# A change to a kernel

A Trainium2 kernel in raw Bass. Each change is traced through the code before it is run; then its result is given, and at the end why.

## The inputs

From the reference program:

~~~python
kernel_name = 'mk_seq_postln_d4_jaxref_r8_ce08e7'
~~~

The reference program's inputs, by name, type and shape:

~~~text
L0_attn_x: float32 [4, 1024, 128]
L0_attn_W_in: float32 [128, 128]
L0_attn_W_router: float32 [4, 128]
L0_attn_W_kv: float32 [256, 128]
L0_attn_W_beta: float32 [128, 128]
L0_attn_b_beta: float32 [4, 32]
L0_attn_W_q: float32 [32, 128]
L0_attn_W_out: float32 [128, 32]
L0_ffn_cn_w1: float32 [128, 128]
L0_ffn_cn_b1: float32 [128]
L0_ffn_cn_w2: float32 [128, 64]
L0_ffn_cn_b2: float32 [64]
L0_ffn_cn_w3: float32 [64, 32]
L0_ffn_cn_b3: float32 [32]
L0_ffn_cn_w4: float32 [32, 1]
L0_ffn_cn_b4: float32 [1]
L0_ffn_gc_w1: float32 [128, 64]
L0_ffn_gc_b1: float32 [64]
L0_ffn_gc_w2: float32 [64, 32]
L0_ffn_gc_b2: float32 [32]
L0_ffn_gc_w3: float32 [32, 1]
L0_ffn_gc_b3: float32 [1]
L0_ffn_adaptive_range: float32 [1]
L1_attn_pre_norm_w: float32 [128]
L1_attn_conv_w: float32 [128, 1, 4]
L1_attn_conv_b: float32 [128]
L1_attn_w_a: float32 [128, 128]
L1_attn_w_i: float32 [128, 128]
L1_attn_w_v: float32 [128, 128]
L1_attn_out_proj_w: float32 [128, 128]
L1_attn_decay_bias: float32 [128]
L1_attn_ffn_norm_w: float32 [128]
L1_attn_w_gate_up: float32 [1024, 128]
L1_attn_w_down: float32 [128, 512]
L1_ffn_weights: float32 [128, 128]
L1_ffn_scale: float32 [128]
L1_ffn_bias: float32 [128]
L2_attn_W_in: float32 [128, 136]
L2_attn_b_in: float32 [136]
L2_attn_W_g: float32 [136, 8]
L2_attn_b_g: float32 [8]
L2_attn_W_out: float32 [136, 128]
L2_attn_b_out: float32 [128]
L2_ffn_w_gate: float32 [352, 128]
L2_ffn_w_up: float32 [352, 128]
L2_ffn_w_down: float32 [128, 352]
L3_attn_ln1_w: float32 [2, 128]
L3_attn_ln2_w: float32 [2, 128]
L3_attn_x_maa: float32 [2, 128]
L3_attn_w_maa: float32 [2, 128]
L3_attn_k_maa: float32 [2, 128]
L3_attn_v_maa: float32 [2, 128]
L3_attn_r_maa: float32 [2, 128]
L3_attn_g_maa: float32 [2, 128]
L3_attn_tm_w1: float32 [2, 128, 160]
L3_attn_tm_w2: float32 [2, 5, 32, 128]
L3_attn_td_w1: float32 [2, 128, 64]
L3_attn_td_w2: float32 [2, 64, 128]
L3_attn_time_decay: float32 [2, 2, 64]
L3_attn_time_first: float32 [2, 2, 64]
L3_attn_Wr: float32 [2, 128, 128]
L3_attn_Wk: float32 [2, 128, 128]
L3_attn_Wv: float32 [2, 128, 128]
L3_attn_Wo: float32 [2, 128, 128]
L3_attn_Wg: float32 [2, 128, 128]
L3_attn_gn_w: float32 [2, 128]
L3_attn_gn_b: float32 [2, 128]
L3_attn_ck_maa: float32 [2, 128]
L3_attn_cr_maa: float32 [2, 128]
L3_attn_cWk: float32 [2, 128, 384]
L3_attn_cWv: float32 [2, 384, 128]
L3_attn_cWr: float32 [2, 128, 128]
L3_attn_ln_out_w: float32 [128]
L3_ffn_Wqkv: float32 [6, 128, 3072]
L3_ffn_q_scale: float32 [6, 64]
L3_ffn_k_scale: float32 [6, 64]
L3_ffn_Wo: float32 [6, 1024, 128]
L3_ffn_ln_g: float32 [6, 128]
L3_ffn_ln_b: float32 [6, 128]
L3_ffn_W1: float32 [6, 128, 682]
L3_ffn_b1: float32 [6, 682]
L3_ffn_W2: float32 [6, 341, 128]
L3_ffn_b2: float32 [6, 128]
~~~

## The kernel

This version passes the check below. Parts that the changes do not touch are left out, as marked.

~~~python
from contextlib import ExitStack
import numpy as np
import concourse.bass as bass
import concourse.mybir as mybir
F32 = mybir.dt.float32
U32 = mybir.dt.uint32
ALU = mybir.AluOpType
ACT = mybir.ActivationFunctionType
AX = mybir.AxisListType.X
P = 128
BATCH, SEQ = 4, 1024
TOK = BATCH * SEQ
TILE = 512
# ... lines 14 to 18 left out
        self.at = {}
# ... lines 20 to 24 left out
        self.name, self.eng, self.sems, self.known, self.found = name, eng, sems, known, found
        self.layer, self.n, self.loops = None, 0, {}
    def enter(self, layer, bias=0):
        self.layer, self.n = layer, bias
# ... lines 29 to 35 left out
        self.found.at[key] = (self.layer, self.name, tuple(self.loops), self.n)
    def did(self, label=None):
        self.n += 1
        if label is not None:
            self.name_last(*(label if isinstance(label, tuple) else (label,)))
        return self.sems[self.layer, self.name], 1
    def loaded(self, label=None):
        self.n += 15
        return self.did(label)[0], 16
    def last(self):
        return self._value(self.layer, self.name, tuple(self.loops), self.n, 0, None)
    def after(self, *label, back=0, of=None, layer=None):
        key = (layer or self.layer, *label)
        if self.known is None:
            return self.sems[layer or self.layer, self.name], 1
        return self._value(*self.known.at[key], back, of)
# ... lines 52 to 59 left out
        value = n
# ... lines 61 to 78 left out
        at = self.fori.__enter__()
# ... lines 80 to 93 left out
BLK, NST = 4, 32
STEPS = 32
PARTS = 1
NB = BLK // PARTS
HALF = NB * NST
# ... lines 99 to 101 left out
QBLK, HID = 16, 352
# ... lines 103 to 127 left out
    at, n = {}, 0
    for name, a in parts.items():
        at[name] = (n, a.shape[1], a.shape[0])
# ... lines 131 to 181 left out
        self.phase, self.per_turn, self.filled, self.drained = phase, per_turn, 0, 0
class Core:
    def __init__(self, nc, ctx, ins, out, places, known, found, layers):
# ... lines 185 to 189 left out
        self.sems["setup", "sync_steps"] = ctx.enter_context(nc.semaphore("sync_steps"))
# ... lines 191 to 201 left out
        self.small = sb("small", [P, 2048])
        self.small2 = sb("small2", [P, 512])
        self.half = ctx.enter_context(nc.sbuf_tensor("constants_bf16", [P, P + 2 * 4 * 64], mybir.dt.bfloat16))
        self.heads = sb("heads", [P, 160])
        ps = ctx.enter_context(nc.psum_tensor("banks", [P, BANKS, TILE], F32))
        self.bank = [ps[:, n, :] for n in range(BANKS)]
# ... lines 208 to 211 left out
        at, n, rows = self.const_at[name]
        return self.const[0:rows, at:at + n]
    def w(self, layer, name, a=0, n=None):
        at, m, rows = self.w_at[layer][name]
# ... lines 216 to 233 left out
    def product(self, e, ring, pairs, rows=P, cols=TILE, implied=False):
        bank, label = self.fill(e, ring, implied)
# ... lines 236 to 238 left out
    def norm_pe(self, e, tag, src, sq, ready, centre=True, mean="mean"):
# ... lines 240 to 246 left out
    def norm_act(self, e, tag, src, sq, ready, eps, centre=True):
# ... lines 248 to 262 left out
    def norm_dve(self, e, tag, src, sq, dst, ready, scale=None, centre=True):
# ... lines 264 to 280 left out
    def begin(self, e, layer, bias=0):
        before = "setup" if layer == self.layers[0] else self.layers[self.layers.index(layer) - 1]
# ... lines 283 to 289 left out
    bank, label = core.drain(e, core.to_dve)
# ... lines 291 to 294 left out
    st = core.b[7]
    cut = lambda a, n: st[:, a:a + n]
# ... lines 297 to 333 left out
    logit_bank, out_bank = [core.bank[5], core.bank[6]], core.bank[4]
    def values(s, label):
        for h in range(PARTS):
            mm = nc.tensor.matmul(core.bank[s % 2 * 2 + h][:, 0:HALF], u["xrep"][:, s, :], w("wv", h * HALF, HALF),
                                  start=True, stop=False, skip_group_check=True)
        mm.then_inc(*e.did(label))
    def logits(g, m):
        bank = logit_bank[g % 2]
# ... lines 342 to 416 left out
        bank, label = core.drain(e, core.to_act)
# ... lines 418 to 424 left out
        bank, label = core.drain(e, core.to_act)
# ... lines 426 to 430 left out
    def repeat_x(g, start, label, turn=None):
# ... lines 432 to 484 left out
    for row in (0, 32, 64):
# ... lines 486 to 488 left out
        bank, label = core.drain(e, core.to_dve)
# ... lines 490 to 492 left out
        bank, label = core.drain(e, core.to_dve)
        nc.vector.tensor_copy(u["lg"][:, tok(t)], bank).then_inc(*e.did(label))
    for h in range(2):
        bank, label = core.drain(e, core.to_dve)
# ... lines 497 to 499 left out
    chain = lambda: dve.wait_ge(*e.last())
# ... lines 501 to 503 left out
    row = [u["sq"][:, n * SEQ:(n + 1) * SEQ] for n in range(BLK)]
# ... lines 505 to 559 left out
    cut = lambda a, h: a[:, h * HALF:(h + 1) * HALF].rearrange("p (n i) -> p n i", n=NB)
    with e.turns("time", SEQ // STEPS) as turn:
        at = bass.ds(turn * STEPS, STEPS)
# ... lines 563 to 604 left out
        bank, label = core.drain(e, core.to_dve)
# ... lines 606 to 610 left out
        bank, label = core.drain(e, core.to_dve)
# ... lines 612 to 615 left out
        bank, label = core.drain(e, core.to_dve)
        nc.vector.reciprocal(u["lg"][:, tok(t)], bank).then_inc(*e.did(label))
    for t in range(TILES):
        sq = u["sq"][:, tok(t)]
# ... lines 620 to 682 left out
    for n, (rows, bias, func) in enumerate([(64, "gc_b1", ACT.Gelu), (32, "gc_b2", ACT.Gelu), (P, "gc_b3", ACT.Sigmoid)]):
        bank, label = core.drain(e, core.to_act)
# ... lines 685 to 688 left out
        for n, (rows, bias, func) in enumerate([(P, "cn_b1", ACT.Gelu), (64, "cn_b2", ACT.Gelu),
                                                (32, "cn_b3", ACT.Gelu), (P, "cn_b4", ACT.Sigmoid)]):
# ... lines 691 to 702 left out
    chain = lambda: dve.wait_ge(*e.last())
# ... lines 704 to 770 left out
        bank, label = core.drain(e, core.to_act)
# ... lines 772 to 776 left out
        bank, label = core.drain(e, core.to_act)
# ... lines 778 to 797 left out
    chain = lambda: dve.wait_ge(*e.last())
# ... lines 799 to 803 left out
        at = s * SEQ
# ... lines 805 to 824 left out
        bank, label = core.drain(e, core.to_dve)
# ... lines 826 to 869 left out
        bank, label = core.drain(e, core.to_dve)
# ... lines 871 to 874 left out
        bank, label = core.drain(e, core.to_dve)
# ... lines 876 to 906 left out
    chain = lambda: dve.wait_ge(*e.last())
# ... lines 908 to 912 left out
        bank, label = core.drain(e, core.to_dve)
        nc.vector.tensor_scalar(b[0][:, tok(t)], bank, w("scale"), w("bias"), ALU.mult, ALU.add).then_inc(
            *e.did(label))
# ... lines 916 to 944 left out
        bank, label = core.drain(e, core.to_act)
        nc.scalar.activation(b[0][:, tok(t)], bank, ACT.Identity, bias=w("bin_e")).then_inc(*e.did(label))
        bank, label = core.drain(e, core.to_act)
# ... lines 948 to 950 left out
        bank, label = core.drain(e, core.to_act)
# ... lines 952 to 958 left out
    chain = lambda: dve.wait_ge(*e.last())
# ... lines 960 to 970 left out
        bank, label = core.drain(e, core.to_dve)
# ... lines 972 to 977 left out
SLOT = 2048
def round_fp4(core, e, tag, mag, sign, out, other, n, weights_of_sign=True):
    nc, sm = core.nc, core.small
    tt, ts, stt = nc.vector.tensor_tensor, nc.vector.tensor_scalar, nc.vector.scalar_tensor_tensor
    chain = lambda: e.eng.wait_ge(*e.last())
    k = n // QBLK
    scale, inverse = sm[:, 0:k], sm[:, 1024:1024 + k]
# ... lines 985 to 1015 left out
    half = lambda a, g: a[:, g % 2 * SLOT:g % 2 * SLOT + SLOT]
    return dict(
        wq=b[8], gate_t=b[7][:, 0:HID], up_t=b[7][:, HID:2 * HID], down_t=b[7][:, 2 * HID:2 * HID + 3 * P],
# ... lines 1019 to 1022 left out
WCOLS = [("gate", 0), ("up", 3 * P), ("down", 6 * P)]
# ... lines 1024 to 1029 left out
        bank, label = core.fill(e, core.to_act)
# ... lines 1031 to 1036 left out
        bank, label = core.fill(e, core.to_dve)
        for k, (a, m) in enumerate(KC):
            mm = nc.tensor.transpose(bank[:, a:a + m], u["wq"][0:m, WCOLS[n][1] + k * P:WCOLS[n][1] + (k + 1) * P],
                                     ident[0:m, 0:m])
        mm.then_inc(*e.did(label))
    bank, label = core.fill(e, core.to_dve)
    for k, (a, m) in enumerate(KC):
        mm = nc.tensor.transpose(bank[0:m, k * P:(k + 1) * P], u["wq"][:, 6 * P + a:6 * P + a + m], ident)
# ... lines 1045 to 1053 left out
    def up(g):
        pe.wait_ge(*e.after("xq_t", g))
        for j in range(4):
            a = g * TILE + j * P
            core.product(e, core.to_act, [(u["xq_t"][:, a:a + P], u["gate_t"])], cols=HID)
            core.product(e, core.to_dve, [(u["xq_t"][:, a:a + P], u["up_t"])], cols=HID)
# ... lines 1060 to 1077 left out
    for w, at, n in [("gate", 0, 3 * P), ("up", 3 * P, 3 * P), ("down", 6 * P, HID)]:
# ... lines 1079 to 1082 left out
        bank, label = core.drain(e, core.to_act)
# ... lines 1084 to 1121 left out
        cut = slice(g * SEQ, (g + 1) * SEQ)
# ... lines 1123 to 1125 left out
        bank, label = core.drain(e, core.to_dve)
# ... lines 1127 to 1134 left out
        bank, label = core.drain(e, core.to_dve)
# ... lines 1136 to 1145 left out
        bank, label = core.drain(e, core.to_dve)
# ... lines 1147 to 1159 left out
RL, HS, WC = 2, 64, 16
# ... lines 1161 to 1327 left out
def rwkv_vector(core, e):
# ... lines 1329 to 1332 left out
    chain = lambda: dve.wait_ge(*e.last())
# ... lines 1334 to 1345 left out
    for r in range(RL):
# ... lines 1347 to 1366 left out
        C, X, R, K, V, OUT, T = b[0], b[6], b[2], b[3], b[4], b[1], b[7]
# ... lines 1368 to 1505 left out
DEPTH, HEADS, HEAD, WIN = 6, 16, 64, 32
GROUPS = HEADS // 4
SUBS = TILE // P
HALVES = SEQ // TILE
QUARTERS, QTOK = 4, SEQ // 4
# ... lines 1511 to 1514 left out
SLOTS = 12
STREAMS = ("moved", "xs", "xs2", "wk", "wq", "vo", "ffn", "keys_out", "keys_in", "queries_out", "queries_in",
           "pair0", "pair1", "fold0", "fold1")
def local_shapes():
    f = np.float32
    half = np.arange(0, HEAD, 2, dtype=f)
# ... lines 1521 to 1524 left out
    scale = np.power(base[None], (t[:, None] - SEQ // 2) / f(WIN // 2)).astype(f)
    cos, sin, inv = np.cos(freqs), np.sin(freqs), f(1) / scale
# ... lines 1527 to 1535 left out
def local_layout(i):
    out = {"qk": [], "vo": [], "ffn": [], "scale": []}
    n = HEADS * HEAD
    for d in range(DEPTH):
        g = lambda k: i["L3_ffn_" + k][d]
        qkv = g("Wqkv")
        units = lambda a: a.reshape(P, GROUPS, 4, 2, 32).transpose(0, 1, 3, 2, 4).reshape(P, -1)
# ... lines 1543 to 1546 left out
        for side, at in (("a", 0), ("gate", INNER)):
            w["b1" + side] = rows_of(col(g("b1")[at:at + INNER]))
        out["ffn"].append(w)
        half = lambda k, u: np.tile(col(g(k)[32 * u:32 * u + 32]), (4, 1))
# ... lines 1551 to 1556 left out
class Work:
    def __init__(self, banks):
        self.banks, self.filled = banks, 0
    def place(self, e, *name):
        order = (e.known or e.found).order[e.layer]
        return self.banks[order.index(name) % len(self.banks)] if name in order else self.banks[0]
    def fill(self, e, *name):
# ... lines 1564 to 1566 left out
        if e.known is not None:
# ... lines 1568 to 1570 left out
            elif e.loops:
                again = max(m for m in range(len(order)) if m % n == k % n)
                e.eng.wait_ge(*e.after("freed", *order[again], back=1))
        return self.banks[k % n]
def local_buffers(core):
    b = core.b
    cut = lambda a, at, n: a[:, at:at + n]
    units = lambda a, n: a.rearrange("p (g u t) -> p g u t", u=2, t=n)
# ... lines 1579 to 1585 stand in the diff
        prob=[cut(b[5], n * 1024, 1024).rearrange("p (c k) -> p c k", c=HEADS) for n in range(2)],
# ... lines 1587 to 1603 stand in the diff
def earlier(f):
    return (f - 1, {}) if f else (QUARTERS - 1, {"back": 1})
def ffn_w(core, name, a=0, n=None):
    at, m, rows = core.w_at["ffn"][name]
    return core.wbuf[1][0:rows, at + a:at + (m if n is None else a + n)]
def shifted_load(sp, dst, Z, start, n, first):
    skip = 1 if first else 0
# ... lines 1611 to 1613 left out
def entry_sync(core, e):
    sp, u, d_ = e.eng, local_buffers(core), core.dram
# ... lines 1616 to 1618 left out
    st = core.streams(e)
# ... lines 1620 to 1649 left out
def hold(core, e, sem, value):
    e.eng.wait_ge(sem, value)
    if e.loops:
        e.eng.sem_inc(core.sems["setup", "sync_steps"], 1)
def norms_out_in(core, st, sp, e, name, f):
    u, n = local_buffers(core), NAMES.index(name)
    kind = ("keys", "queries")[n]
    pf, kw = earlier(f)
    hold(core, e, *e.after("inverse", f, name))
    if e.layer == "local":
        hold(core, e, *e.after(kind + "_in", pf, **kw))
    scratch = core.dram["norms"][16 * n:16 * n + 16, :]
    sp.dma_start(scratch, u["inverse"][n][0:P:8, :]).then_inc(*st[kind + "_out"].loaded((kind + "_out", f)))
    hold(core, e, *st[kind + "_out"].after(kind + "_out", f))
    if e.layer == "local":
        hold(core, e, *e.after("scaled", pf, name, GROUPS - 1, **kw))
    for r in range(4):
        src = scratch.rearrange("(g r) t -> r g t", r=4)[r].unsqueeze(0).broadcast_to([32, GROUPS, QTOK])
        sp.dma_start(u["norms"][32 * r:32 * r + 32, n], src).then_inc(
            *st[kind + "_in"].loaded((kind + "_in", f) if r == 3 else None))
def local_sync(core, e):
    sp, u, d_ = e.eng, local_buffers(core), core.dram
# ... lines 1672 to 1675 left out
    st = core.streams(e)
    for s in st.values():
        s.enter("local", bias=4096)
    with e.turns("turn", TURNS, also=st.values()) as turn:
        for f in range(QUARTERS):
            slot = (f + 2) % 4
            if f == 2:
                hold(core, e, *e.after("ffn_added", 1, back=1))
            hold(core, e, *e.after("value", slot, 1, 3, **({"back": 1} if f < 2 else {})))
            start = ((turn if f < 2 else turn + 1) % BATCH) * SEQ + slot * QTOK
# ... lines 1686 to 1691 stand in the diff
                top, low = shifted_load(sp, u["xs2"], u["Z"], ((turn + 3) % BATCH) * SEQ, SEQ, True)
                top.then_inc(*st["xs2"].loaded())
                low.then_inc(*st["xs2"].loaded("xs2"))
# ... lines 1695 to 1709 stand in the diff
                sp.dma_start(core.b[3][:, 2048:4096], d_["vo"][vrow, :]).then_inc(*st["vo"].loaded("vo"))
    for s in st.values():
        s.leave()
    e.leave()
def exit_sync(core, e):
    sp, u, d_ = e.eng, local_buffers(core), core.dram
    for sem, n in e.everything("local"):
        sp.wait_ge(sem, n)
    e.enter("exit")
    st = core.streams(e)
# ... lines 1720 to 1731 left out
class LocalTensor:
    def __init__(self, core, e):
        self.core, self.e, self.nc, self.pe, self.u = core, e, core.nc, e.eng, local_buffers(core)
        core.work.filled = 0
    def project(self, f, name, g):
        e, pe, u, a = self.e, self.pe, self.u, (f + 1) % QUARTERS
        if g == 0 and e.layer == "local":
            if name == "K":
                pf, kw = earlier(f)
                pe.wait_ge(*e.after("xs", pf, **kw))
            if f == 3:
                pe.wait_ge(*e.after("w" + name.lower()))
        elif g == 0:
            pe.wait_ge(*e.after("xs"))
            pe.wait_ge(*e.after("cleared"))
            pe.wait_ge(*e.after("w" + name.lower()))
        bank = self.core.work.fill(e, f, name, g)
        for n in range(2):
            mm = self.nc.tensor.matmul(bank[:, n * QTOK:(n + 1) * QTOK], u["w" + name.lower()][:, (2 * g + n) * P:(2 * g + n + 1) * P],
                                       u["xs"][:, a * QTOK:(a + 1) * QTOK], start=True, stop=True)
        mm.then_inc(*e.did(("filled", f, name, g)))
    def sums(self, f, name):
        e, pe, u = self.e, self.pe, self.u
        bank = self.core.work.fill(e, f, name, "sums")
        pe.wait_ge(*e.after("squares", f, name, GROUPS - 1))
        for n in range(2):
            for g in range(GROUPS):
                mm = self.nc.tensor.matmul(bank[32 * g:32 * g + 32, 0:QTOK], self.core.c("spread"),
# ... lines 1760 to 1766 stand in the diff
            pe.wait_ge(*e.after("scaled", pf, "Q", GROUPS - 1, **kw))
        pe.wait_ge(*(e.after("lowered", f, 0) if jj else e.after("lowered", pf, 1, **kw)))
        n = SUBS * 2 * WIN
        lo = P + (n if f == 0 and jj == 0 else 0)
        for bank in u["score_banks"]:
# ... lines 1772 to 1836 stand in the diff
        mm.then_inc(*e.did(("back", f)))
    def mean(self, h):
        e, pe = self.e, self.pe
        bank = self.core.work.fill(e, "mean", h)
        if h == 0:
            pe.wait_ge(*e.after("xs2"))
            if e.layer == "local":
                pe.wait_ge(*e.after("cleared", back=1))
# ... lines 1845 to 1848 left out
        bank = self.core.work.fill(e, "variance", h)
# ... lines 1850 to 1852 left out
    def up(self, h, k):
        e, pe = self.e, self.pe
        a, n = IC[k]
        if k == 0:
            pe.wait_ge(*e.after("normed", h))
        for side, at in (("gate", INNER + a), ("a", a)):
            bank = self.core.work.fill(e, side, h, k)
            self.nc.tensor.matmul(bank[0:n], ffn_w(self.core, "w1", at, n), self.u["normed"][h], start=True,
                                  stop=True).then_inc(*e.did(("filled", side, h, k)))
    def down(self, h):
# ... lines 1863 to 1865 left out
        for k, (a, n) in enumerate(IC):
            mm = self.nc.tensor.matmul(bank, ffn_w(self.core, "w2", k * P, P)[0:n], self.u["gated"][k][0:n],
                                       start=k == 0, stop=k == len(IC) - 1)
        mm.then_inc(*e.did(("filled", "down", h)))
def entry_tensor(core, e):
# ... lines 1871 to 1876 left out
    for d in range(DEPTH):
        e.eng.wait_ge(*e.after("pair", d))
        for c in range(4):
            if d:
                e.eng.wait_ge(*e.after("fold", d - 1, c))
            for g in range(GROUPS):
                head = 4 * g + (c - 2 * (g // 2)) % 4
                rows, at = slice(head % 2 * HEAD, (head % 2 + 1) * HEAD), head // 2 * P
                mm = core.nc.tensor.matmul(core.bank[3 + c][:, g * P:(g + 1) * P], u["pairs"][d % 2][rows, at:at + P],
# ... lines 1886 to 1905 left out
def entry_vector(core, e):
# ... lines 1907 to 1909 left out
    n = SUBS * 2 * WIN
    for name, at, m in (("ident", 0, P), ("mask", P, n), ("mask_first", P + n, n)):
        nc.vector.tensor_copy(core.half[:, at:at + m], core.c(name)).then_inc(*e.did())
    table = u["scales"].rearrange("p (d c) -> p d c", c=6)
    for c in (2, 5):
# ... lines 1915 to 1921 stand in the diff
    dve.wait_ge(*e.last())
    dve.wait_ge(*e.after("tables"))
    for name in NAMES:
        for g in range(GROUPS):
            v.rope(3, name, g)
        v.guard(3, name)
    for d in range(DEPTH):
        for c in (1, 3):
            dve.wait_ge(*e.after("pairs", d, c))
# ... lines 1931 to 1936 left out
def entry_pool(core, e):
# ... lines 1938 to 1943 left out
    for name in NAMES:
        for g in range(GROUPS):
            p.scale(3, name, g)
    e.leave()
def local_tensor(core, e):
    core.begin(e, "local", bias=4096)
# ... lines 1950 to 1978 stand in the diff
            if f >= 2:
                t.down(f - 2)
    e.leave()
class LocalScalar:
    def __init__(self, core, e):
        self.core, self.e, self.nc, self.act, self.u = core, e, core.nc, e.eng, local_buffers(core)
    def square(self, f, name, g):
        e, act, u = self.e, self.act, self.u
        act.wait_ge(*e.after("filled", f, name, g))
        if name == "Q":
            act.wait_ge(*e.after("filled", f, "K", "sums"))
        elif e.layer == "local":
            pf, kw = earlier(f)
            act.wait_ge(*e.after("filled", pf, "Q", "sums", **kw))
        self.nc.scalar.activation(u["sq"][g], self.core.work.place(e, f, name, g), ACT.Square).then_inc(
            *e.did(("squares", f, name, g)))
    def inverse(self, f, name):
        e, act, n = self.e, self.act, NAMES.index(name)
        r = self.u["inverse"][n]
        act.wait_ge(*e.after("guarded", f, name))
        self.nc.scalar.activation(r, r, ACT.Ln, scale=(1.0, 1.0 / 64)[n]).then_inc(*e.did())
        act.wait_ge(*e.last())
        self.nc.scalar.activation(r, r, ACT.Exp, scale=-0.5).then_inc(*e.did(("inverse", f, name)))
    def exps(self, f, jj):
        e, act = self.e, self.act
# ... lines 2004 to 2023 stand in the diff
        e, act = self.e, self.act
        act.wait_ge(*e.after("centred", h))
        self.nc.scalar.activation(self.u["fsq"][h], self.u["xs2"][:, tok(h)], ACT.Square).then_inc(
            *e.did(("fsquares", h)))
    def ffn_inverse(self, h):
        e, act = self.e, self.act
        act.wait_ge(*e.after("filled", "variance", h))
        self.nc.scalar.activation(self.u["fsq"][h], self.core.work.place(e, "variance", h), ACT.Ln,
                                  bias=self.core.c("eps5")).then_inc(*e.did(("freed", "variance", h)))
        act.wait_ge(*e.last())
        self.nc.scalar.activation(self.u["fsq"][h], self.u["fsq"][h], ACT.Exp, scale=-0.5).then_inc(
            *e.did(("frstd", h)))
    def gelus(self, h, ks):
        e, act = self.e, self.act
        self.nc.scalar.preload_act_table(ACT.Gelu)
        for k in ks:
            n = IC[k][1]
            act.wait_ge(*e.after("filled", "gate", h, k))
            if e.layer == "local" and h == 0:
                act.wait_ge(*e.after("gated", 1, k, back=1))
            elif h:
                act.wait_ge(*e.after("gated", 0, k))
            self.nc.scalar.activation(self.u["gelu"][k][0:n], self.core.work.place(e, "gate", h, k)[0:n], ACT.Gelu,
                                      bias=ffn_w(self.core, "b1gate", k, 1)[0:n]).then_inc(*e.did(("freed", "gate", h, k)))
        self.nc.scalar.preload_act_table_set(LN_EXP)
def local_scalar(core, e):
    core.begin(e, "local", bias=4096)
    a = LocalScalar(core, e)
# ... lines 2052 to 2080 stand in the diff
        self.core, self.e, self.nc, self.dve, self.u = core, e, core.nc, e.eng, local_buffers(core)
    def chain(self):
        self.dve.wait_ge(*self.e.last())
    def rope(self, f, name, g):
        e, dve, u, n = self.e, self.dve, self.u, NAMES.index(name)
        p, a, bank = 4 * n + g, (f + 1) % QUARTERS, self.core.work.place(e, f, name, g)
        m, stt = u["m"][p % 4], self.nc.vector.scalar_tensor_tensor
        dve.wait_ge(*e.after("squares", f, name, g))
        if name == "Q":
            dve.wait_ge(*e.after("turned_pair", f, "K", g))
        elif e.layer == "local":
            pf, kw = earlier(f)
            dve.wait_ge(*e.after("turned_pair", pf, "Q", g, **kw))
        at = slice(a * QTOK, (a + 1) * QTOK)
        cos, sin = u["table"][2 - 2 * n][:, at], u["table"][3 - 2 * n][:, at]
# ... lines 2096 to 2102 left out
    def guard(self, f, name):
        e, dve, n = self.e, self.dve, NAMES.index(name)
        dve.wait_ge(*e.after("filled", f, name, "sums"))
        if e.layer == "local":
            pf, kw = earlier(f)
            dve.wait_ge(*e.after(("keys", "queries")[n] + "_out", pf, **kw))
        self.nc.vector.tensor_scalar(self.u["inverse"][n], self.core.work.place(e, f, name, "sums")[:, 0:QTOK], 1e-24, None,
                                     ALU.max).then_inc(*e.did(("freed", f, name, "sums")))
        e.name_last("guarded", f, name)
    def lower(self, f, jj):
        e, dve, u = self.e, self.dve, self.u
        top, prob = u["top"][jj], u["prob"][jj]
        dve.wait_ge(*e.after("scored", f, jj))
        banks = [bank.rearrange("p (h k) -> p h k", h=8) for bank in u["score_banks"]]
        for b, bank in enumerate(banks):
            self.nc.vector.tensor_reduce(top[:, 8 * b:8 * b + 8], bank, AX, ALU.max).then_inc(*e.did())
        self.chain()
        for b, bank in enumerate(banks):
            self.nc.vector.tensor_tensor(prob[:, 8 * b:8 * b + 8, :], bank,
                                         top[:, 8 * b:8 * b + 8].unsqueeze(2).broadcast_to([P, 8, 2 * WIN]),
                                         ALU.subtract).then_inc(*e.did())
        e.name_last("lowered", f, jj)
    def normalise(self, f, jj):
        e, dve, u = self.e, self.dve, self.u
        p, total = u["prob"][jj], u["total"][jj]
        dve.wait_ge(*e.after("exp", f, jj))
        self.nc.vector.tensor_reduce(total, p, AX, ALU.add).then_inc(*e.did())
        self.chain()
        self.nc.vector.reciprocal(total, total).then_inc(*e.did())
        self.chain()
# ... lines 2133 to 2140 stand in the diff
        e, dve, u = self.e, self.dve, self.u
        dve.wait_ge(*e.after("back", f))
        dve.wait_ge(*e.last())
        y = u["Z"][:, bass.ds(start, QTOK)]
        self.nc.vector.tensor_tensor(y, y, u["out_bank"][:, 2 * P:4 * P], ALU.add).then_inc(*e.did(("added", f)))
    def centre(self, h):
        e, dve = self.e, self.dve
        xf = self.u["xs2"][:, tok(h)]
        dve.wait_ge(*e.after("filled", "mean", h))
        self.nc.vector.tensor_tensor(xf, xf, self.core.work.place(e, "mean", h), ALU.subtract).then_inc(
# ... lines 2151 to 2164 left out
    def gate(self, h, k):
        e, dve, n = self.e, self.dve, IC[k][1]
        dve.wait_ge(*e.after("freed", "gate", h, k))
        dve.wait_ge(*e.after("filled", "a", h, k))
        if h:
            dve.wait_ge(*e.after("filled", "down", 0))
        elif e.layer == "local":
            dve.wait_ge(*e.after("filled", "down", 1, back=1))
        self.nc.vector.scalar_tensor_tensor(self.u["gated"][k][0:n], self.core.work.place(e, "a", h, k)[0:n],
                                            ffn_w(self.core, "b1a", k, 1)[0:n], self.u["gelu"][k][0:n], ALU.add,
                                            ALU.mult).then_inc(*e.did(("freed", "a", h, k)))
        e.name_last("gated", h, k)
    def ffn_add(self, h, start):
        e, dve = self.e, self.dve
        dve.wait_ge(*e.after("filled", "down", h))
        dve.wait_ge(*e.last())
# ... lines 2181 to 2184 left out
def local_vector(core, e):
    core.begin(e, "local", bias=4096)
    v = LocalVector(core, e)
    with e.turns("turn", TURNS) as turn:
# ... lines 2189 to 2227 stand in the diff
        pool.wait_ge(*e.after("freed", f, name, g))
# ... lines 2229 to 2243 stand in the diff
        e, pool, u, a = self.e, self.pool, self.u, (f + 1) % QUARTERS
        if a == QUARTERS - 1:
            return
        pool.wait_ge(*e.after("keys_in", f))
        pool.wait_ge(*e.last())
# ... lines 2249 to 2276 stand in the diff
    for h in range(HALVES):
        t.variance(h)
    for h in range(HALVES):
        for k in range(len(IC)):
            t.up(h, k)
# ... lines 2282 to 2284 left out
    core.norm_pe(e, "ln", core.b[1], core.b[2], ("y",))
    e.leave()
def exit_scalar(core, e):
# ... lines 2288 to 2293 stand in the diff
        a.ffn_inverse(h)
    for h in range(HALVES):
        a.gelus(h, range(3))
# ... lines 2297 to 2382 left out
def build(make, layers=LAYERS):
    found = Counts()
    program(*make(), None, found, layers)
    last = make()
# ... lines 2387 to 2392 left out
def run_layers(inputs, layers, bacc, launch):
# ... lines 2394 to 2396 left out
    local = local_layout(i)
# ... lines 2398 to 2415 left out
~~~

## The check

Each version is built for the chip and then run in the instruction-level simulator with its race detector on. The run must end, and the outputs must be finite and agree with the reference within bounds. A version can fail by a data race, a semaphore race, a deadlock, NaN or inf, wrong values, a read of memory that it has not written, or a refusal by the build. The simulator fills memory that was never written with NaN and refuses most reads of bytes that still belong to an earlier tile.

## Change 1, to the kernel above

~~~diff
--- before.py
+++ after.py
@@ -1579,7 +1579,7 @@
     even = core.wbuf[0]
     return dict(
         Z=b[8], Q=[units(cut(b[1], n * 2048, 2048), QTOK) for n in range(2)],
-        K=[units(cut(b[2], n * 2048, 2048), QTOK) for n in range(2)],
+        K=[units(cut(a, 0, 2304), WIN + QTOK) for a in (b[2], b[0])],
         norms=cut(b[3], 0, 2048).rearrange("p (n g t) -> p n g t", n=2, t=QTOK),
         vo=cut(b[3], 2048, 2048).rearrange("p (r c) -> p r c", r=4),
         table=[cut(b[4], n * SEQ, SEQ) for n in range(4)],
@@ -1587,17 +1587,16 @@
         probT=[cut(b[5], (2 + n) * 1024, 1024).rearrange("p (c w q) -> p c w q", c=HEADS, w=2) for n in range(2)],
         slots=[cut(b[6], n * TILE, TILE) for n in range(8)] + [cut(b[7], n * TILE, TILE) for n in range(4)],
         wk=cut(b[7], 2048, 1024), wq=cut(b[7], 3072, 1024),
-        m=[cut(b[0], n * 1024, 1024) for n in range(2)] + [cut(core.small, n * 1024, 1024) for n in range(2)],
-        sq=[cut(b[0], 2048 + n * TILE, TILE) for n in range(4)],
+        m=[cut(a, 2304, 1024) for a in (b[2], b[0])] + [cut(core.small, n * 1024, 1024) for n in range(2)],
+        sq=[cut(a, 3328, TILE) for a in (b[2], b[0])] + [cut(even, 3584 + n * TILE, TILE) for n in range(2)],
         xs=cut(core.x, 0, SEQ), xs2=cut(core.x, SEQ, SEQ),
         fsq=[cut(core.x, 2 * SEQ + n * TILE, TILE) for n in range(2)],
         normed=[cut(core.x, 3 * SEQ + n * TILE, TILE) for n in range(2)],
         gelu=[cut(even, n * TILE, TILE) for n in range(3)], gated=[cut(even, 1536 + n * TILE, TILE) for n in range(3)],
-        inverse=[cut(even, 3072 + n * QTOK, QTOK) for n in range(2)], attention=cut(even, 3584, QTOK),
-        before=[units(cut(core.small2, n * 256, 256), WIN) for n in range(2)],
+        inverse=[cut(even, 3072 + n * QTOK, QTOK) for n in range(2)], attention=cut(b[2], 3840, QTOK),
         top=[cut(core.heads, 32 * n, 16) for n in range(2)], total=[cut(core.heads, 32 * n + 16, 16) for n in range(2)],
         scales=cut(core.heads, 64, 42), scale=cut(core.heads, 106, 6),
-        pairs=[cut(b[6], n * 2048, 2048) for n in range(2)], folded=[cut(b[5], n * 2048, 2048) for n in range(2)],
+        pairs=[cut(b[6], n * 2048, 2048) for n in range(2)], folded=[cut(b[1], 2048, 2048), cut(b[5], 0, 2048)],
         score_banks=core.bank[3:5], value_banks=core.bank[5:7], out_bank=core.bank[7],
     )
 NAMES = ("K", "Q")
@@ -1686,6 +1685,15 @@
             top, low = shifted_load(sp, u["xs"][:, slot * QTOK:(slot + 1) * QTOK], u["Z"], start, QTOK, slot == 0)
             top.then_inc(*st["xs"].loaded())
             low.then_inc(*st["xs"].loaded(("xs", f)))
+            norms_out_in(core, st, sp, e, "K", f)
+            row = bass.ds(((turn + 1) // BATCH) * P, P)
+            if f == 2:
+                hold(core, e, *e.after("filled", f, "K", 3))
+                sp.dma_start(u["wk"], d_["qk"][row, 0:1024]).then_inc(*st["wk"].loaded("wk"))
+            norms_out_in(core, st, sp, e, "Q", f)
+            if f == 2:
+                hold(core, e, *e.after("filled", f, "Q", 3))
+                sp.dma_start(u["wq"], d_["qk"][row, 1024:2048]).then_inc(*st["wq"].loaded("wq"))
             if f == 0:
                 hold(core, e, *e.after("added", 0))
                 hold(core, e, *e.after("ffn_added", 1, back=1))
@@ -1695,15 +1703,6 @@
                 width = core.wsize["ffn"]
                 sp.dma_start(core.wbuf[1][:, 0:width], d_["ffn"][bass.ds(((turn + 3) // BATCH) * P, P), :]).then_inc(
                     *st["ffn"].loaded("ffn"))
-            norms_out_in(core, st, sp, e, "K", f)
-            row = bass.ds(((turn + 1) // BATCH) * P, P)
-            if f == 2:
-                hold(core, e, *e.after("filled", f, "K", 3))
-                sp.dma_start(u["wk"], d_["qk"][row, 0:1024]).then_inc(*st["wk"].loaded("wk"))
-            norms_out_in(core, st, sp, e, "Q", f)
-            if f == 2:
-                hold(core, e, *e.after("filled", f, "Q", 3))
-                sp.dma_start(u["wq"], d_["qk"][row, 1024:2048]).then_inc(*st["wq"].loaded("wq"))
             if f == 3:
                 hold(core, e, *e.after("value", 3, 1, 3))
                 vrow = bass.ds((((turn + 1) % TURNS) // BATCH) * P, P)
@@ -1760,7 +1759,7 @@
                                            u["sq"][g][:, n * QTOK:(n + 1) * QTOK], start=n == 0, stop=n == 1,
                                            skip_group_check=True)
         mm.then_inc(*e.did(("filled", f, name, "sums")))
-    def scores(self, f, jj):
+    def score_masks(self, f, jj):
         e, pe, u, nc, core = self.e, self.pe, self.u, self.nc, self.core
         pf, kw = earlier(f)
         if jj == 0:
@@ -1772,65 +1771,62 @@
             nc.tensor.matmul(bank.rearrange("p (g k) -> p g k", g=2), core.half[:, 0:P],
                              core.half[:, lo:lo + n].unsqueeze(1).broadcast_to([P, 2, n]), start=True, stop=False,
                              skip_group_check=True)
+    def score(self, f, jj, win):
+        e, u = self.e, self.u
         place = [bank.rearrange("p (g w k) -> p g w k", g=2, k=2 * WIN) for bank in u["score_banks"]]
-        Q, K, last_keys = u["Q"][f % 2], u["K"][f % 2], u["before"][(f + 1) % 2]
-        for win in range(4):
-            at = jj * P + win * WIN
-            for gi in range(2):
-                for half in range(2):
-                    kw = dict(start=False, stop=half == 1, skip_group_check=True)
-                    for b in range(2):
-                        g = 2 * b + gi
-                        for r in range(4):
-                            rows, c = slice(32 * r, 32 * r + 32), (r + 2 * b) % 4
-                            q, out = Q[rows, g, half, at:at + WIN], place[b][32 * c:32 * c + 32, gi, win, :]
-                            if at:
-                                mm = nc.tensor.matmul(out, q, K[rows, g, half, at - WIN:at + WIN], **kw)
-                                continue
-                            if f:
-                                nc.tensor.matmul(out[:, 0:WIN], q, last_keys[rows, g, half, :], **kw)
-                            mm = nc.tensor.matmul(out[:, WIN:], q, K[rows, g, half, 0:WIN], **kw)
-        mm.then_inc(*e.did(("scored", f, jj)))
-    def values(self, f, jj):
+        Q, K = u["Q"][f % 2], u["K"][f % 2]
+        at = jj * P + win * WIN
+        skip = 0 if f or at else WIN
+        for gi in range(2):
+            for half in range(2):
+                for b in range(2):
+                    g = 2 * b + gi
+                    for r in range(4):
+                        rows, c = slice(32 * r, 32 * r + 32), (r + 2 * b) % 4
+                        mm = self.nc.tensor.matmul(place[b][32 * c:32 * c + 32, gi, win, skip:], Q[rows, g, half, at:at + WIN],
+                                                   K[rows, g, half, at + skip:at + 2 * WIN], start=False, stop=half == 1,
+                                                   skip_group_check=True)
+        if win == 3:
+            mm.then_inc(*e.did(("scored", f, jj)))
+    def value(self, f, jj, win):
         e, pe, u = self.e, self.pe, self.u
-        if f == 0 and jj == 0:
+        if f == 0 and jj == 0 and win == 0:
             pe.wait_ge(*e.after("vo", back=1))
-        for win in range(4):
-            at = (2 * f + jj) * P + win * WIN
-            if win >= 2:
-                pe.wait_ge(*e.after("kept", f, jj, win - 2))
-            elif jj:
-                pe.wait_ge(*e.after("kept", f, 0, win + 2))
-            else:
-                pf, kw = earlier(f)
-                pe.wait_ge(*e.after("kept", pf, 1, win + 2, **kw))
-            bank = u["value_banks"][win % 2]
-            for c in range(4):
-                mm = self.nc.tensor.matmul(bank[32 * c:32 * c + 32, :], u["xs"][:, at:at + WIN], u["vo"][:, c],
-                                           start=True, stop=True)
-            mm.then_inc(*e.did(("value", f, jj, win)))
-    def attend(self, f, jj):
+        at = (2 * f + jj) * P + win * WIN
+        if win >= 2:
+            pe.wait_ge(*e.after("kept", f, jj, win - 2))
+        elif jj:
+            pe.wait_ge(*e.after("kept", f, 0, win + 2))
+        else:
+            pf, kw = earlier(f)
+            pe.wait_ge(*e.after("kept", pf, 1, win + 2, **kw))
+        bank = u["value_banks"][win % 2]
+        for c in range(4):
+            mm = self.nc.tensor.matmul(bank[32 * c:32 * c + 32, :], u["xs"][:, at:at + WIN], u["vo"][:, c],
+                                       start=True, stop=True)
+        mm.then_inc(*e.did(("value", f, jj, win)))
+    def attend(self, q, jj):
         e, pe, u = self.e, self.pe, self.u
-        pe.wait_ge(*e.after("turned", f, jj))
-        pe.wait_ge(*e.after("kept", f, jj, 3))
-        if jj == 0:
-            pe.wait_ge(*e.after("added", f))
+        if e.layer == "local":
+            kw = {"back": 1} if jj and q == QUARTERS - 1 else {}
+            pe.wait_ge(*e.after("turned", q, jj, **kw))
+            pe.wait_ge(*e.after("kept", q, jj, 3, **kw))
+            if jj == 0:
+                pe.wait_ge(*e.after("added", q))
         terms = [(n, g) for n in range(2) for g in range(GROUPS)]
         for n, g in terms:
             for win in range(4):
-                k = (2 * f + jj) * 4 + win
+                k = (2 * q + jj) * 4 + win
                 if k + n > 0:
                     mm = self.nc.tensor.matmul(u["out_bank"][32 * win:32 * win + 32, jj * P:(jj + 1) * P],
                                                u["probT"][jj][:, 4 * g + win, n, :],
                                                u["slots"][(k + n - 1) % SLOTS][:, g * P:(g + 1) * P],
                                                start=(n, g) == (0 if k else 1, 0), stop=(n, g) == terms[-1],
                                                skip_group_check=True)
-        mm.then_inc(*e.did(("attended", f, jj)))
+        mm.then_inc(*e.did(("attended", q, jj)))
     def turn_back(self, f):
         e, pe, u = self.e, self.pe, self.u
-        if e.layer == "local":
-            pf, kw = earlier(f)
-            pe.wait_ge(*e.after("attention", pf, **kw))
+        pe.wait_ge(*e.after("attention", f))
         for n in range(2):
             mm = self.nc.tensor.transpose(u["out_bank"][:, (2 + n) * P:(3 + n) * P], u["attention"][:, n * P:(n + 1) * P],
                                           self.core.c("ident"))
@@ -1915,7 +1911,7 @@
         nc.vector.tensor_scalar(table[:, :, c:c + 1], table[:, :, c:c + 1], -1.0, None, ALU.mult).then_inc(*e.did())
     dve.wait_ge(*e.last())
     nc.vector.tensor_copy(u["scale"], u["scales"][:, 0:6]).then_inc(*e.did())
-    nc.vector.memset(u["attention"], 0.0).then_inc(*e.did())
+    nc.vector.memset(u["probT"][1].rearrange("p c w q -> p (c w q)"), 0.0).then_inc(*e.did())
     dve.wait_ge(*e.after("moved"))
     nc.vector.memset(u["xs"][64:P, 0:1], 0.0).then_inc(*e.did())
     nc.vector.memset(u["xs2"][64:P, 0:1], 0.0).then_inc(*e.did("cleared"))
@@ -1950,29 +1946,43 @@
     t = LocalTensor(core, e)
     with e.turns("turn", TURNS):
         for f in range(QUARTERS):
-            t.scores(f, 0)
-            t.project(f, "K", 0)
-            t.project(f, "K", 1)
-            t.turn_back(f)
-            t.project(f, "K", 2)
-            t.values(f, 0)
-            t.scores(f, 1)
+            for g in range(3):
+                t.project(f, "K", g)
+            t.attend((f - 1) % QUARTERS, 1)
             t.project(f, "K", 3)
+            t.value(f, 0, 0)
+            t.value(f, 0, 1)
             t.sums(f, "K")
             t.project(f, "Q", 0)
-            t.attend(f, 0)
+            t.score_masks(f, 0)
+            t.score(f, 0, 0)
             t.project(f, "Q", 1)
+            t.score(f, 0, 1)
+            t.turn_back(f)
             t.project(f, "Q", 2)
+            t.score(f, 0, 2)
+            t.project(f, "Q", 3)
+            t.score(f, 0, 3)
+            t.sums(f, "Q")
+            t.value(f, 0, 2)
+            t.value(f, 0, 3)
             if f == 1:
                 t.variance(0)
                 t.variance(1)
-            t.values(f, 1)
-            t.project(f, "Q", 3)
-            t.sums(f, "Q")
+            if f == 3:
+                for win in range(4):
+                    t.value(f, 1, win)
             if f >= 2:
-                for k in range(3):
-                    t.up(f - 2, k)
-            t.attend(f, 1)
+                t.up(f - 2, 0)
+            for win in range(4):
+                if f < 3:
+                    t.value(f, 1, win)
+                if win == 0:
+                    t.score_masks(f, 1)
+                t.score(f, 1, win)
+                if f >= 2 and win < 2:
+                    t.up(f - 2, win + 1)
+            t.attend(f, 0)
             if f == 0:
                 t.mean(0)
                 t.mean(1)
@@ -2004,20 +2014,22 @@
         act.wait_ge(*e.after("lowered", f, jj))
         p = self.u["prob"][jj].rearrange("p c k -> p (c k)")
         self.nc.scalar.activation(p, p, ACT.Exp).then_inc(*e.did(("exp", f, jj)))
-    def keep_values(self, f, jj):
+    def keep_value(self, f, jj, win):
         e, act, u, n = self.e, self.act, self.u, 2 * f + jj
-        if n >= 2:
-            act.wait_ge(*e.after("attended", f - 1, jj))
-        else:
-            act.wait_ge(*e.after("attended", QUARTERS - 1, 1, back=1))
-        for win in range(4):
-            act.wait_ge(*e.after("value", f, jj, win))
-            self.nc.scalar.activation(u["slots"][(4 * n + win) % SLOTS], u["value_banks"][win % 2], ACT.Copy).then_inc(
-                *e.did(("kept", f, jj, win)))
+        if win == 0:
+            if jj or f == 0:
+                act.wait_ge(*e.after("attended", (f - 1) % QUARTERS, 1))
+            else:
+                act.wait_ge(*e.after("attended", f - 1, 0))
+        act.wait_ge(*e.after("value", f, jj, win))
+        self.nc.scalar.activation(u["slots"][(4 * n + win) % SLOTS], u["value_banks"][win % 2], ACT.Copy).then_inc(
+            *e.did(("kept", f, jj, win)))
     def attention(self, f):
         e, act, u = self.e, self.act, self.u
-        act.wait_ge(*e.after("attended", f, 1))
-        act.wait_ge(*e.after("back", f))
+        act.wait_ge(*e.after("attended", (f - 1) % QUARTERS, 1))
+        if e.layer == "local":
+            pf, kw = earlier(f)
+            act.wait_ge(*e.after("back", pf, **kw))
         self.nc.scalar.activation(u["attention"], u["out_bank"][:, 0:2 * P], ACT.Copy).then_inc(
             *e.did(("attention", f)))
     def ffn_squares(self, h):
@@ -2052,29 +2064,36 @@
     core.nc.scalar.preload_act_table_set(LN_EXP)
     with e.turns("turn", TURNS):
         for f in range(QUARTERS):
-            a.square(f, "K", 0)
-            a.square(f, "K", 1)
-            a.exps(f, 0)
-            a.square(f, "K", 2)
+            for g in range(GROUPS):
+                a.square(f, "K", g)
+            a.keep_value(f, 0, 0)
+            a.keep_value(f, 0, 1)
+            a.square(f, "Q", 0)
+            a.attention(f)
+            a.inverse(f, "K")
             if f == 1:
                 a.ffn_squares(0)
                 a.ffn_squares(1)
-            a.keep_values(f, 0)
-            a.square(f, "K", 3)
-            a.inverse(f, "K")
-            a.square(f, "Q", 0)
-            a.exps(f, 1)
-            a.square(f, "Q", 1)
-            a.square(f, "Q", 2)
+            for g in range(1, GROUPS):
+                a.square(f, "Q", g)
+            a.keep_value(f, 0, 2)
+            a.keep_value(f, 0, 3)
+            a.inverse(f, "Q")
             if f == 1:
                 a.ffn_inverse(0)
                 a.ffn_inverse(1)
-            a.keep_values(f, 1)
-            a.square(f, "Q", 3)
-            a.inverse(f, "Q")
+            if f == 3:
+                for win in range(4):
+                    a.keep_value(f, 1, win)
+            a.exps(f, 0)
             if f >= 2:
-                a.gelus(f - 2, range(3))
-            a.attention(f)
+                a.gelus(f - 2, range(1))
+            if f < 3:
+                for win in range(4):
+                    a.keep_value(f, 1, win)
+            if f >= 2:
+                a.gelus(f - 2, range(1, 3))
+            a.exps(f, 1)
     e.leave()
 class LocalVector:
     def __init__(self, core, e):
@@ -2133,8 +2152,11 @@
         self.nc.vector.tensor_tensor(p, p, total.unsqueeze(2).broadcast_to([P, HEADS, 2 * WIN]), ALU.mult).then_inc(
             *e.did())
         self.chain()
-        pf, kw = earlier(f)
-        dve.wait_ge(*e.after("attended", pf, jj, **kw))
+        if jj:
+            dve.wait_ge(*e.after("attended", (f - 1) % QUARTERS, 1))
+        else:
+            pf, kw = earlier(f)
+            dve.wait_ge(*e.after("attended", pf, 0, **kw))
         self.nc.vector.transpose(u["probT"][jj].rearrange("p c w q -> p (c w q)").bitcast(U32),
                                  p.rearrange("p c k -> p (c k)").bitcast(U32)).then_inc(*e.did(("turned", f, jj)))
     def add(self, f, start):
@@ -2189,39 +2211,40 @@
         old = ((turn + 3) % BATCH) * SEQ
         for f in range(QUARTERS):
             if f == 3:
-                e.eng.wait_ge(*e.last())
+                v.chain()
                 core.nc.vector.tensor_scalar(v.u["scale"], v.u["scales"][:, bass.ds(((turn + 1) // BATCH) * 6, 6)], 1.0, None,
                                              ALU.mult).then_inc(*e.did())
                 v.chain()
+            for name in NAMES:
+                for g in range(GROUPS):
+                    v.rope(f, name, g)
+                v.guard(f, name)
             v.lower(f, 0)
-            v.rope(f, "K", 0)
-            v.rope(f, "K", 1)
             v.add(f, (turn % BATCH) * SEQ + (f - 1) * QTOK if f else old + 3 * QTOK)
-            v.normalise(f, 0)
-            v.rope(f, "K", 2)
-            v.lower(f, 1)
-            v.rope(f, "K", 3)
-            v.guard(f, "K")
-            v.rope(f, "Q", 0)
-            v.normalise(f, 1)
-            v.rope(f, "Q", 1)
-            v.rope(f, "Q", 2)
             if f == 1:
                 v.norm(0)
+            if f >= 2:
+                v.gate(f - 2, 0)
+            v.normalise(f, 0)
+            if f == 1:
                 v.norm(1)
-            v.rope(f, "Q", 3)
-            v.guard(f, "Q")
+            if f >= 2:
+                v.gate(f - 2, 1)
+                v.gate(f - 2, 2)
+            v.lower(f, 1)
             if f == 0:
                 v.centre(0)
                 v.centre(1)
             if f >= 2:
-                for k in range(3):
-                    v.gate(f - 2, k)
                 v.ffn_add(f - 2, old)
+            v.normalise(f, 1)
     e.leave()
 class LocalPool:
     def __init__(self, core, e):
         self.core, self.e, self.nc, self.pool, self.u = core, e, core.nc, e.eng, local_buffers(core)
+    def tokens(self, f, name):
+        a = self.u[name][(f + 1) % 2]
+        return a if name == "Q" else a[:, :, :, WIN:]
     def add(self, f, name, g):
         e, pool, u, n = self.e, self.pool, self.u, NAMES.index(name)
         m = u["m"][(4 * n + g) % 4]
@@ -2229,15 +2252,16 @@
         if g == 0 and e.layer == "local":
             pf, kw = earlier(f)
             pool.wait_ge(*e.after("scored", pf, 1, **kw))
-        dst = u[name][(f + 1) % 2][:, g].rearrange("p u t -> p (u t)")
-        self.nc.gpsimd.tensor_tensor(dst, m[:, 0:2 * QTOK], m[:, 2 * QTOK:], ALU.add).then_inc(
+        dst = self.tokens(f, name)[:, g]
+        cos, sin = (m[:, k * 2 * QTOK:(k + 1) * 2 * QTOK].rearrange("p (u t) -> p u t", u=2) for k in range(2))
+        self.nc.gpsimd.tensor_tensor(dst, cos, sin, ALU.add).then_inc(
             *e.did(("turned_pair", f, name, g)))
     def scale(self, f, name, g):
         e, pool, u, n = self.e, self.pool, self.u, NAMES.index(name)
         if g == 0:
             pool.wait_ge(*e.after(("keys", "queries")[n] + "_in", f))
             pool.wait_ge(*e.last())
-        x = u[name][(f + 1) % 2][:, g]
+        x = self.tokens(f, name)[:, g]
         self.nc.gpsimd.tensor_tensor(x, x, u["norms"][:, n, g].unsqueeze(1).broadcast_to([P, 2, QTOK]), ALU.mult).then_inc(
             *e.did(("scaled", f, name, g)))
     def keep_last(self, f):
@@ -2249,28 +2273,25 @@
         if e.layer == "local":
             pool.wait_ge(*e.after("scored", f, 0))
         norms = u["norms"][:, 0, :, QTOK - WIN:].unsqueeze(2).broadcast_to([P, GROUPS, 2, WIN])
-        self.nc.gpsimd.tensor_tensor(u["before"][a % 2], u["K"][a % 2][:, :, :, QTOK - WIN:], norms, ALU.mult).then_inc(
-            *e.did(("before", f)))
+        self.nc.gpsimd.tensor_tensor(u["K"][(a + 1) % 2][:, :, :, 0:WIN], u["K"][a % 2][:, :, :, QTOK:], norms,
+                                     ALU.mult).then_inc(*e.did(("before", f)))
 def local_pool(core, e):
     core.begin(e, "local", bias=4096)
     p = LocalPool(core, e)
     with e.turns("turn", TURNS):
         for f in range(QUARTERS):
-            for g in range(GROUPS):
-                p.add(f, "K", g)
-            p.add(f, "Q", 0)
-            p.add(f, "Q", 1)
+            for name in NAMES:
+                for g in range(GROUPS):
+                    p.add(f, name, g)
             p.keep_last(f)
-            for g in range(GROUPS):
-                p.scale(f, "K", g)
-            p.add(f, "Q", 2)
-            p.add(f, "Q", 3)
-            for g in range(GROUPS):
-                p.scale(f, "Q", g)
+            for name in NAMES:
+                for g in range(GROUPS):
+                    p.scale(f, name, g)
     e.leave()
 def exit_tensor(core, e):
     core.begin(e, "exit")
     t = LocalTensor(core, e)
+    t.attend(QUARTERS - 1, 1)
     t.turn_back(0)
     for h in range(HALVES):
         t.mean(h)
@@ -2288,6 +2309,7 @@
     core.begin(e, "exit")
     a = LocalScalar(core, e)
     core.nc.scalar.preload_act_table_set(LN_EXP)
+    a.attention(0)
     for h in range(HALVES):
         a.ffn_squares(h)
     for h in range(HALVES):
~~~

### Trace

1. The hunks in order.
- `local_buffers`: K moves to `b[2]`/`b[0]`, columns 0:2304. `m[0:2]` takes 2304:3328 and `sq[0:2]` 3328:3840 of the same two. `sq[2:4]` goes to `even` 3584:4608, `attention` to `b[2]` 3840:4096, and `folded` to `b[1]` 2048:4096 and `b[5]` 0:2048. `before` is gone.
- `local_sync`: the norm transfers and the wk/wq loads move ahead of the xs2 and ffn loads.
- `LocalTensor`: `scores` is split into `score_masks` and `score`, and `values` into `value`. `attend` gets new waits, and `turn_back` waits for `attention(f)`.
- `entry_vector`: the zero memset goes to `probT[1]` instead of `attention`.
- `local_tensor`: new order, one window at a time.
- `LocalScalar`: `keep_value` per window, `attention(f)` reads quarter f-1, and the stream has a new order.
- `normalise`: new `attended` waits. `local_vector`: new order.
- `LocalPool`: K is addressed with a WIN offset, and `keep_last` writes the first 32 columns of the other K.
- Exit: an added `attend(3, 1)` and `attention(0)`.

2. Layout in b[0] and b[2]. K has 4 groups * 2 * 288 = 2304 columns. Then `m` ends at 3328, `sq` at 3840, `attention` at 4096. None of these overlap, and 4096 equals SEQ * BATCH. In `even`, `inverse` ends at 3584, where `sq[2]` starts, and `sq[3]` ends at 4608. The width of `wbuf[0]` is on left-out lines, so that end cannot be checked.

3. Does `folded` collide with live entry data? Entry works on f = 3, which writes index (3+1)%2 = 0, so Q[0] = `b[1]` 0:2048. `folded[0]` is the Q[1] half. `probT[1]` is `b[5]` 3072:4096 and `folded[1]` stops at 2048. Both close.

4. K prefix. `score` at f, at = 0 reads `K[f%2]` columns 0:64, that is 32 kept keys plus the first 32 own keys. With at = 32 it reads 32:96, again previous window and own window. For f = 0, at = 0, `skip` is 32, so the output is `[..., 32:]` and K is 32:64. `keep_last(f)` with a = (f+1)%4 writes `K[(a+1)%2]`, which is `K[f%2]`, for quarter a+1. `scores(f, 0)` still reads that K's prefix, and `pool.wait_ge(*e.after("scored", f, 0))` precedes the write. `score(f, 1, 0)` starts at column 128, so it does not touch the prefix. Closed.

5. The out bank (bank 7). In iteration f: `attend(f-1, 1)` writes P:2P, `attention(f)` reads 0:2P after `attended(f-1, 1)`, `turn_back(f)` writes 2P:4P after `attention(f)`, `add(f)` reads after `back`, and `attend(f, 0)` waits for `added(f)`. The next `attend(f, 1)` follows on the same engine. The two engines alternate on the bank. The Trainium skill's PSUM page has a starting matmul clear written-bits over the bank's touched quadrants, not data. The other half's group is complete by then, so its sum survives.

6. First trip of that pipeline. In turn 0, f = 0, `attend(3, 1)` multiplies the zeroed `probT[1]`, giving zeros in P:2P if the slots are finite. No printed line writes columns 0:P of bank 7 before `attention(0)` copies them; formerly `attention` itself was zeroed. Their transpose would be added to Z at 3*SEQ + 3*QTOK. Entry lines 1886-1905 are left out, so whether something clears them is not visible. This remains a possible wrong value or unwritten read.

7. Slots. `keep_value(f, 0, 0)` for f >= 1 waits `attended(f-1, 0)`, which in PE order covers `attended(f-2, 1)`. With n = 2f it writes windows 8f..8f+3, for f >= 2 reusing windows 8f-12..8f-9. Those are read by `attend` of (f-2, 1), plus one by (f-1, 0) reading 8f-9. Both are covered. For jj = 1, windows 8f+4.. reuse 8f-8.., read up to `attend(f-1, 1)`, which is waited for. Closed.

8. Sync order. At f = 0, `norms_out_in` waits for `inverse(0, K)` and `inverse(0, Q)`. ACT reaches them after `attention(0)` and `keep_value(0, 0, 3)`, none of which needs xs2. xs2 is needed first by `mean` at the end of f = 0. At f = 2, wk waits for `filled(2, K, 3)`, and project f = 3 waits for wk. No cycle here.

9. Work banks. The fixed roles are `score_banks=core.bank[3:5]`, `value_banks=core.bank[5:7]`, `out_bank=core.bank[7]`. PSUM has eight banks, so at most banks 0, 1, 2 are left for `Work`, n = 3. `return self.banks[k % n]` reuses the bank of fill k-3, and the reuse has to follow its `freed` mark; the printed loop branch shows the same kind of wait for the wrap-around.

10. Fill order at f = 2 on PE: K0..K3, K sums, Q0..Q3, Q sums, then gate0, a0, gate1, a1, gate2, a2, down. Each `up` fills "gate" and then "a". The reuse pairs among the `up` fills are:
- a1 needs gate0 freed.
- gate2 needs a0 freed.
- a2 needs gate1 freed.

Who frees gate1? `gelus`, through `then_inc(*e.did(("freed", "gate", h, k)))` on ACT.

11. PE in the f = 2 tail: `up(0, 0)`. Win 0: `value(2, 1, 0)`, masks, `score(2, 1, 0)`, `up(0, 1)`. Win 1: `value(2, 1, 1)`, `score(2, 1, 1)`, `up(0, 2)`. Win 2: `value(2, 1, 2)`, and so on. The line is `if f >= 2 and win < 2: t.up(f - 2, win + 1)`, so `up(0, 2)` precedes `value(2, 1, 2)`.

12. ACT at f = 2: `exps(2, 0)`, `a.gelus(f - 2, range(1))`, which frees gate0 only, then `if f < 3:` all four `keep_value(2, 1, win)`, and only after those `a.gelus(f - 2, range(1, 3))`. `keep_value(2, 1, 2)` has `act.wait_ge(*e.after("value", f, jj, win))` with win = 2.

13. Can the two meet? Before the critical point:
- a1 passes once gelu 0 has run. That needs `exps(2, 0)` and so `lowered(2, 0)`, which vector issues after the ropes; `scored(2, 0)` is already on PE.
- gate2 passes once vector has run `gate(0, 0)`, which needs gelu 0 and a0. Both hold.
- `keep_value(2, 1, 0)` and `(2, 1, 1)` pass, as their values are issued in wins 0 and 1.

Then PE stands at a2, waiting for gate1 freed. ACT stands at `keep_value(2, 1, 2)`, waiting for value (2, 1, 2), which is behind a2 on PE. PE matmuls start in program order per the Trainium skill's TensorE page, and ACT is a strict FIFO, so neither goes around its wait. No other engine frees gate1. This is a cycle.

14. Could a coarser semaphore count release it? The mark for gate1 is a count on ACT's layer semaphore, reached only after all four `kept` increments and gelu 1. ACT stops after the second `kept`, so the count is short. The f = 3 trip escapes, because values (3, 1, *) and their keeps come before any `up`. The f = 2 trip does not, and it occurs in turn 0. The former order issued `t.values(f, 1)` before all three `up` calls, so it had no such cycle.

15. Weighing. The doubt in step 6 depends on hidden lines and, if only a stale value, would show in the results at the end. The cycle in steps 10 to 14 holds on every schedule and stops turn 0 at f = 2. The only unseen part is the exact wait in `fill`, which three free banks force. The forecast is a hang, with PE at the "a" fill of `up(0, 2)` and ACT at `keep_value(2, 1, 2)`.

Verdict before the run: it deadlocks (chance of passing: 6 in 100).

### Result

The version deadlocked.

~~~text
DeadlockException: Deadlock detected!
simulate(): machine quiescent with 10 timeline(s) still parked — deadlock:
  Core 0: ACT waits for PE, PE waits for ACT.
  The program has branches, so an instruction said to be still to come may never run.
  Core 0: ACT is stuck at I-12820 (Activation, kernel.py:2025): local_tensor_done (Sem145) is 4170 and must be >= 4172. PE I-6897 (Matmult, kernel.py:1749) adds 1 on each pass of its loop, and PE is stuck in that loop at I-8262; 109 more instructions would add to it.
  Core 0: PE is stuck at I-8262 (Matmult, kernel.py:1856): local_scalar_done (Sem146) is 4169 and must be >= 4172. ACT I-12467 (Activation, kernel.py:2003) adds 1 on each pass of its loop, and ACT is stuck in that loop at I-12820; 103 more instructions would add to it.
  Core 0: SP is stuck at I-448 (EventSemaphore, just before kernel.py:1661): local_scalar_done (Sem146) is 4169 and must be >= 4184. ACT I-12467 (Activation, kernel.py:2003) adds 1 on each pass of its loop, and ACT is stuck in that loop at I-12820; 103 more instructions would add to it.
  Core 0: DVE is stuck at I-21184 (RegisterAlu, just before kernel.py:2195): local_scalar_done (Sem146) is 4169 and must be >= 4172. ACT I-12467 (Activation, kernel.py:2003) adds 1 on each pass of its loop, and ACT is stuck in that loop at I-12820; 103 more instructions would add to it.
  ... the rest is left out
~~~

## Trying a fix

Steps 10 to 14 hold. ACT's 4170 against 4172 lacks a2 and `value(2, 1, 2)` on PE; PE's 4169 against 4172 lacks two keeps and gelu 1 on ACT. `up(f - 2, 2)` must follow the fourth value; ACT's order can stay.

~~~diff
--- before.py
+++ after.py
@@ -1981,6 +1981,6 @@
                     t.score_masks(f, 1)
                 t.score(f, 1, win)
-                if f >= 2 and win < 2:
-                    t.up(f - 2, win + 1)
+                if f >= 2 and win in (0, 3):
+                    t.up(f - 2, 1 if win == 0 else 2)
             t.attend(f, 0)
             if f == 0:
~~~

Values 2 and 3 now wait only for keeps 0 and 1, so ACT reaches gelu 1 before a2 needs its bank. The fill order is unchanged, and `lower(2, 1)` finds its scores and `gate(0, 2)` ready. The f = 3 trip already keeps its values first. The main risk is step 6: columns 0:P of bank 7 have no printed clear before `attention(0)`, and wrong values may follow. That makes the result nearly even. Chance of passing: 50 in 100.

The patched version passed the check.

The run confirms that the moved `up` breaks the cycle; the patched version was not run on a chip. The patch cures the fault. It gives up the "up" work between windows 1 and 2, also at f = 3, where no cycle stood. "ACT reaches gelu 1 before a2 needs its bank" is too strong: PE may still wait at a2, but that wait can now end. By the same waits, running gelu 1 between keeps 1 and 2 on ACT would also break this cycle (not run).

## Why change 1 failed

A wait on one in-order engine can end only if nothing that its releasing engine must do first stands behind that wait. This follows from the code's waits, with the skill's statements that matmuls keep program order and ScalarE is strict FIFO. The earlier kernel issued `t.values(f, 1)` before all the `up` calls, and ACT ran `a.keep_values(f, 1)` before the gelus. A chip would hang too (not run).

The trace in hindsight. The trace's forecast of a hang was right, and steps 10 to 14 decided it. Step 5 is false in "The two engines alternate on the bank": three touch bank 7, since `add(f)` on DVE reads `u["out_bank"][:, 2 * P:4 * P]` besides PE and ACT. Its listed waits still order them.

Step 9 inferred three banks and the `fill` wait from partly left-out lines; the counts agree. Step 6 rested on left-out entry lines. The failing run stopped before the end and could not settle it, but the patched version passed with no clear of columns 0:P added, so that doubt did not fail this check. Whether a left-out line clears them is not visible. The width of `wbuf[0]` in step 2 did not make this build refuse.

To carry over. When work is interleaved per window on two in-order engines, list each engine's order beside the other's. Check that the fill that reuses a bank is not issued ahead of a product that its releasing engine must consume before it can free that bank.
